# A change to a kernel

A Trainium2 kernel in raw Bass. Each change is traced through the code before it is run; then its result is given, and at the end why.

## The inputs

From the reference program:

~~~python
kernel_name = 'mk_flamingo_gated_d4_seqx_r4_61c94e'
~~~

The reference program's inputs, by name, type and shape:

~~~text
x: float32 [2, 1024, 256]
ctx_1024: float32 [2, 154, 256]
mask_BxS2_bk0: bool [2, 154]
g_xattn: float32 [4]
g_ffn: float32 [4]
L0_xattn_w_q: float32 [256, 256]
L0_xattn_w_k: float32 [256, 256]
L0_xattn_w_v: float32 [256, 256]
L0_ffn_Wr: float32 [256, 8]
L0_ffn_W1: float32 [8, 256, 1024]
L0_ffn_b1: float32 [8, 1024]
L0_ffn_W2: float32 [8, 1024, 256]
L0_ffn_b2: float32 [8, 256]
L1_xattn_ln_x_g: float32 [256]
L1_xattn_ln_x_b: float32 [256]
L1_xattn_ln_l_g: float32 [256]
L1_xattn_ln_l_b: float32 [256]
L1_xattn_q_gamma: float32 [64]
L1_xattn_k_gamma: float32 [64]
L1_xattn_W_q: float32 [256, 256]
L1_xattn_W_kv: float32 [256, 512]
L1_xattn_W_out: float32 [256, 256]
L1_xattn_b_out: float32 [256]
L1_ffn_W1: float32 [8, 256, 512]
L1_ffn_b1: float32 [8, 512]
L1_ffn_W3: float32 [8, 256, 512]
L1_ffn_b3: float32 [8, 512]
L1_ffn_W2: float32 [8, 512, 256]
L1_ffn_b2: float32 [8, 256]
L1_ffn_Wg: float32 [256, 8]
L1_ffn_bg: float32 [8]
L1_ffn_Wf: float32 [256, 256]
L1_ffn_bf: float32 [256]
L2_xattn_w_sim: float32 [768]
L2_xattn_b_sim: float32 [1]
L2_xattn_W_qv: float32 [1024, 256]
L2_xattn_b_qv: float32 [256]
L2_ffn_gate_w: float32 [8, 256]
L2_ffn_gate_b: float32 [8]
L2_ffn_rms_w: float32 [8]
L2_ffn_w1: float32 [8, 256, 512]
L2_ffn_b1: float32 [8, 512]
L2_ffn_w2: float32 [8, 512, 256]
L2_ffn_b2: float32 [8, 256]
L3_xattn_ln_g: float32 [256]
L3_xattn_ln_b: float32 [256]
L3_xattn_Wq: float32 [256, 1024]
L3_xattn_Wkv: float32 [256, 2048]
L3_xattn_Wm: float32 [256, 1024]
L3_xattn_Wo: float32 [1024, 256]
L3_xattn_bo: float32 [256]
L3_ffn_wg: float32 [32, 256]
L3_ffn_w1: float32 [32, 256, 256]
L3_ffn_w2: float32 [32, 256, 256]
L3_ffn_w3: float32 [32, 256, 256]
L3_ffn_sw1: float32 [256, 256]
L3_ffn_sw2: float32 [256, 256]
L3_ffn_sw3: float32 [256, 256]
~~~

## The kernel

This version passes the check below. Parts that the changes do not touch are left out, as marked.

~~~python
from contextlib import ExitStack, contextmanager
import concourse.bass as bass
from concourse import mybir
F32 = mybir.dt.float32
F32R = mybir.dt.float32r
I32 = mybir.dt.int32
U32 = mybir.dt.uint32
ALU = mybir.AluOpType
ACT = mybir.ActivationFunctionType
AX = mybir.AxisListType
P = 128
BATCH, SEQ, D = 2, 1024, 256
# ... lines 13 to 16 left out
CTX = 154
CTX_REST = CTX - P
CHUNKS = ((0, P), (P, CTX_REST))
EPS = 1e-5
TURN_BANKS = 4
class Steps:
    def __init__(self, engine, sem, first=0):
        self.engine, self.sem, self.first, self.n = engine, sem, first, 0
# ... lines 25 to 27 left out
    def wait(self):
        self.n += 1
        self.engine.wait_ge(self.sem, self.first + self.n)
# ... lines 31 to 43 left out
    for _ in range(3):
# ... lines 45 to 47 left out
def row_statistics(dve, chip, sem, first, source):
    with dve.Fori(0, TILES // 4) as i:
        for u in range(4):
            dve.bn_stats(tile_of(chip.stats, i * 4 + u), tile_of(source, i * 4 + u)).then_inc(sem, 1)
# ... lines 52 to 79 left out
def turn_act(act, chip, s, psum, scale=None, bias=None):
# ... lines 81 to 91 left out
class TurnSemaphores:
    def __init__(self, sem, stage):
        self.staged, self.turned, self.turned_read = sem(f"{stage}_staged"), sem(f"{stage}_turned"), sem(f"{stage}_turned_read")
def scope(nc, stack, stage, clear=True):
    def sb(name, shape, dtype=F32):
        return stack.enter_context(nc.sbuf_tensor(f"{stage}_{name}", shape, dtype))
    def psum(name, shape, dtype=F32):
        return stack.enter_context(nc.psum_tensor(f"{stage}_{name}", shape, dtype))
    semaphores = []
    def sem(name):
        semaphores.append(nc.alloc_semaphore(name=f"{stage}_{name}"))
        return semaphores[-1]
# ... lines 104 to 110 left out
class Chip:
    def __init__(self, nc, stack):
        sb, _, _ = scope(nc, stack, "chip", clear=False)
        self.x = sb("x", [P, TILES, D])
        self.xt = sb("xt", [P, DC, TOKENS])
        self.stage = sb("stage", [P, 2, D])
        self.stats = sb("stats", [P, TILES, 6])
        self.mean = sb("mean", [P, TILES])
        self.inv_std = sb("inv_std", [P, TILES])
        self.small_a = sb("small_a", [P, TILES])
        self.small_b = sb("small_b", [P, TILES])
        self.small_c = sb("small_c", [P, TILES])
        self.shift = sb("shift", [P, TILES])
        self.xn = sb("xn", [P, TILES, D])
        self.before = sb("before", [P, P])
        self.ident = sb("ident", [P, P])
        self.ones = sb("ones", [P, P])
        self.gates = sb("gates", [P, 8])
        self.ctx = sb("ctx", [P, BATCH, 2, D])
        self.ctxt = sb("ctxt", [P, DC, BATCH * CTX])
def setup(nc, chip, I):
    with ExitStack() as stack:
        sb, psum, sem = scope(nc, stack, "setup")
# ... lines 134 to 178 left out
        sb, psum, sem = scope(nc, stack, "l0a")
# ... lines 180 to 361 left out
        yield engine.snap(g, min_val=1, max_val=max_tiles)
# ... lines 363 to 367 left out
def l0_ffn(nc, chip, I):
    E, F = 8, 1024
# ... lines 370 to 372 left out
    MAX_TILES = TILES + E - 1
# ... lines 374 to 376 left out
    with ExitStack() as stack:
        sb, psum, sem = scope(nc, stack, "l0f")
# ... lines 379 to 397 left out
        (loaded, b_loaded, b2_loaded, zeroed, cleared, constants, norm_steps, b1_turned, b1_kept, routed, exped, chose, ranked, route_steps,
         placed, scattered, x_loaded, x_turned, x_kept, h_done, h_kept, y_done, y_kept, y_stored, added, y_free, passed) = (sem(n) for n in (
# ... lines 400 to 406 left out
        def load_expert(engine, e, u):
            engine.dma_start(w1[:, u, :, :], expert(I["L0_ffn_W1"], e).rearrange("(c p) f -> p c f", p=P)).then_inc(w_loaded[u], 16)
            engine.dma_start(w2[:, u, :, :], expert(I["L0_ffn_W2"], e).rearrange("(c p) d -> p c d", p=P)).then_inc(w_loaded[u], 16)
# ... lines 410 to 451 left out
        def _(pe):
# ... lines 453 to 475 left out
            with pe.Fori(0, E // 2) as i:
                for u in range(2):
                    pe.wait_ge(w_loaded[u], i * 32 + 32)
                    pe.sem_inc(passed, 1)
# ... lines 480 to 493 left out
        def _(act):
# ... lines 495 to 501 left out
            def run_expert(e, u, reload):
# ... lines 503 to 508 left out
                if reload:
                    done = act.snap(g, min_val=1, max_val=MAX_TILES + 1)
                    act.wait_ge(y_done, done)
# ... lines 512 to 560 left out
def l1_ffn(nc, chip, I):
    E, F, K = 8, 512, 2
    FC = F // P
    MAX_TILES = K * TILES + E - 1
# ... lines 565 to 567 left out
    with ExitStack() as stack:
        sb, psum, sem = scope(nc, stack, "l1f")
# ... lines 570 to 592 left out
        (loaded, b_loaded, b2_loaded, zeroed, cleared, constants, norm_steps, b_turned, b_kept, routed, exped, chose, ranked,
         route_steps, placed, scattered, x_loaded, x_turned, x_kept, h_done, h3_kept, h13_kept, h_kept, y_done, y_kept,
         y_stored, y_free, passed, mix_steps, mixed_turned, mixed_kept, out_done, added) = (sem(n) for n in (
# ... lines 596 to 603 left out
        def add_output(dve, t):
            dve.wait_ge(out_done, t + 1)
            dve.scalar_tensor_tensor(chip.x[:, t, :], p_h[:, 2 + t % 2, 0:D], chip.gates[:, 5:6], chip.x[:, t, :],
                                     ALU.mult, ALU.add).then_inc(added, 1)
        def load_expert(engine, e, u):
            engine.dma_start(w1[:, u, :, :], expert(I["L1_ffn_W1"], e).rearrange("(c p) f -> p c f", p=P)).then_inc(w_loaded[u], 16)
            engine.dma_start(w3[:, u, :, :], expert(I["L1_ffn_W3"], e).rearrange("(c p) f -> p c f", p=P)).then_inc(w_loaded[u], 16)
            engine.dma_start(w2[:, u, :, :], expert(I["L1_ffn_W2"], e).rearrange("(c p) d -> p c d", p=P)).then_inc(w_loaded[u], 16)
# ... lines 612 to 659 left out
        def _(pe):
# ... lines 661 to 683 left out
            with pe.Fori(0, E // 2) as i:
                for u in range(2):
                    pe.wait_ge(w_loaded[u], i * 48 + 48)
                    pe.sem_inc(passed, 1)
# ... lines 688 to 720 left out
        def _(act):
# ... lines 722 to 728 left out
            def run_expert(e, u, reload):
                with tiles_of_expert(act, tile_counts, e, g, MAX_TILES) as at:
                    act.wait_ge(y_done, at)
                    for first, end in ((0, 2), (2, 3), (3, 4)):
                        act.wait_ge(h13_kept, at * 4 + end)
                        act.activation(hidden[:, first:end, :], h13[:, first:end, :], ACT.Silu).then_inc(h_kept, 1)
                if reload:
                    done = act.snap(g, min_val=1, max_val=MAX_TILES + 1)
                    act.wait_ge(y_done, done)
# ... lines 738 to 816 left out
def l2_attention(nc, chip, I):
    with ExitStack() as stack:
        sb, psum, sem = scope(nc, stack, "l2a")
# ... lines 820 to 851 left out
        def _(pe):
# ... lines 853 to 896 left out
            pe.wait_ge(kept, 2 + TILES)
# ... lines 898 to 942 left out
        def _(pool):
            pool.sem_inc(kept, 2)
            pool.sem_inc(xhq_kept, 1)
            with pool.Fori(0, BATCH_TILES) as i:
                for u in range(BATCH):
                    pool.wait_ge(staged, i * 2 + (u + 1))
                    pool.tensor_copy(tile_of(chip.xn, i + u * BATCH_TILES), chip.stage[:, u, :]).then_inc(kept, 1)
# ... lines 950 to 962 left out
        def _(dve):
# ... lines 964 to 972 left out
            def normalize(i):
                for u in range(BATCH):
                    t = i + u * BATCH_TILES
                    dve.wait_ge(kept, i * 2 + (u + 1))
# ... lines 977 to 1016 left out
def l2_ffn(nc, chip, I):
    E, F = 8, 512
    FC = F // P
    BLOCK = 512
    BLOCKS = TOKENS // BLOCK
    with ExitStack() as stack:
        sb, psum, sem = scope(nc, stack, "l2f")
# ... lines 1024 to 1030 left out
        best, root, weight, other = (sb(n, [P, TILES]) for n in ("best", "root", "weight", "other"))
# ... lines 1032 to 1039 left out
        w_hi_made, w_lo_made, x_hi_made, x_lo_made, lo_made, passed = (sem(n) for n in ("w_hi_made", "w_lo_made", "x_hi_made", "x_lo_made", "lo_made", "passed"))
# ... lines 1041 to 1047 left out
        def pairs(engine, run):
# ... lines 1049 to 1065 left out
        def _(pool):
            with pool.Fori(0, E // 2) as i:
                for u in range(2):
                    pool.wait_ge(w_loaded[u], i * 32 + 32)
                    pool.wait_ge(y_done, i * (4 * BLOCKS) + (2 * (u + 1) * BLOCKS + 1))
                    pool.sem_inc(passed, 1)
                    pool.tensor_copy(w_hi[:, u, :, :], w[:, u, :, :]).then_inc(w_hi_made, 1)
        @block.tensor
        def _(pe):
# ... lines 1075 to 1088 left out
            def run(i, more):
                first = more
                def make_hidden(n):
# ... lines 1092 to 1098 left out
                    for f in range(FC):
                        pe.wait_ge(h_kept, at * FC + (f + 1))
                        for c in range(DC):
                            columns = slice(c * F + f * P, c * F + (f + 1) * P)
# ... lines 1103 to 1127 left out
        def _(act):
# ... lines 1129 to 1135 left out
            with act.Fori(0, E // 2) as i:
# ... lines 1137 to 1151 left out
        def _(dve):
# ... lines 1153 to 1173 left out
            inverse_root(dve, step, root[:], best[:], 1.0 / E, 1.1920929e-07, (weight[:], other[:]))
# ... lines 1175 to 1203 left out
            pairs(dve, run)
# ... lines 1205 to 1208 left out
            step(dve.tensor_scalar(other[:], weight[:], 1e-6, None, ALU.add))
            step(dve.reciprocal(other[:], other[:]))
            step(dve.tensor_tensor(weight[:], weight[:], other[:], ALU.mult))
            step(dve.tensor_scalar(weight[:], weight[:], chip.gates[:, 6:7], None, ALU.mult))
            with dve.Fori(0, TILES // 4) as i:
# ... lines 1214 to 1219 left out
KEY_CHUNKS = 10
BLOCK = 512
BLOCKS_PER_BATCH = SEQ // BLOCK
SLOTS_OF_UNIT = 2 * BLOCKS_PER_BATCH * KEY_CHUNKS
GROUPS = 4
# ... lines 1225 to 1230 stand in the diff
    if part == "kc":
        return slice(SEQ, KEYS)
    return slice(int(part[1]) * BLOCK, (int(part[1]) + 1) * BLOCK)
def head_rows(h):
    return (slice(0, HEAD), slice(HEAD, P)) if h == 0 else (slice(HEAD, P), slice(0, HEAD))
# ... lines 1236 to 1239 left out
class Uses:
    def __init__(self, names, done, read, maxima):
        self.names, self.done, self.read, self.maxima = names, done, read, maxima
    def bank(self, name):
        return self.names.index(name) % 2
    def done_with(self, name):
        return self.done + (self.names.index(name) + 1)
    def read_before(self, name):
        return self.read + self.names.index(name) // 2
    def read_with(self, name):
        return self.read + (self.names.index(name) // 2 + 1)
class Attention:
    def __init__(self, sb, psum, sem, projected, gate, split=False, out_t=None):
        self.gate, self.split = gate, split
        self.lag = 4 if split else 2
        self.pt_slots = 6 if split else 4
        self.exp_slots = 4
        self.prepares = 8 if split else 7
        self.q1 = sb("q1", [P, 2, 2, SEQ], F32R)
        self.q2 = sb("q2", [P, 2, 2, SEQ], F32R)
        self.k1 = sb("k1", [P, 2, 2, KEYS], F32R)
        self.k2 = sb("k2", [P, 2, 2, KEYS], F32R)
        self.v = sb("v", [P, 2, KEY_CHUNKS, 2, HEAD + 1], F32R if split else F32)
        self.pt = sb("pt", [P, 4, BLOCK])
        if split:
            self.v_lo = sb("v_lo", [P, 2, KEY_CHUNKS, 2, HEAD + 1], F32R)
            self.pt_hi, self.pt_lo = sb("pt_hi", [P, self.pt_slots, BLOCK], F32R), sb("pt_lo", [P, self.pt_slots, BLOCK], F32R)
            self.v_kept, self.lo_made = sem("v_kept"), sem("lo_made")
        self.maxima = sb("maxima", [P, 16])
        self.minus = sb("minus", [8, 8])
        self.out = sb("out", [P, 2, BLOCK])
        self.totals = sb("totals", [P, BLOCK // P])
        self.inverse = sb("inverse", [1, BLOCK])
        self.shared = sb("shared", [P, BLOCK])
        self.out_t = sb("out_t", [P, 2, SEQ]) if out_t is None else out_t
        self.banks = banks = psum("banks", [P, 6, 512])
        self.s_bank, self.st_bank, self.o_bank = banks[:, 0:3, :], banks[:, 3:5, :], banks[:, 5, :]
# ... lines 1277 to 1283 stand in the diff
        self.spread_done, self.ot_done, self.passed = sem("spread_done"), sem("ot_done"), sem("passed")
        self.parts = Q_PARTS + V_PARTS if projected else ()
        self.first_order = list(self.parts + ("nA", "nB"))
        if projected:
            self.order = list(Q_PARTS + V_PARTS + FIRST_OUT + ("nA",) + LAST_OUT + ("nB",))
        else:
            self.order = list(FIRST_OUT + ("nA",) + LAST_OUT + ("nB",))
        self.prologue = Uses(self.first_order, 0, 0, 0)
    def uses_before(self, unit):
        first, each = len(self.first_order), len(self.order)
        return unit * each + first, unit * (each // 2) + first // 2
    def cycle(self, unit):
        done, read = self.uses_before(unit)
# ... lines 1297 to 1309 stand in the diff
def attention_prepare(pool, chip, a):
    ones = lambda ap: pool.memset(ap.bitcast(F32), 1.0).then_inc(a.prepared, 1)
    zeros = lambda ap: pool.memset(ap.bitcast(F32), 0.0).then_inc(a.prepared, 1)
    ones(a.k2[HEAD:HEAD + 8, :, 0, :])
    zeros(a.k2[0:HEAD, :, 1, :])
    zeros(a.q2[0:HEAD, :, 1, :])
    pool.wait_ge(a.prepared, 2)
    ones(a.k2[0:8, :, 1, :])
    ones(a.v[:, :, :, :, HEAD:HEAD + 1])
    if a.split:
# ... lines 1320 to 1325 stand in the diff
    bank = a.side[:, uses.bank(name), :]
    if not (isinstance(unit, int) and uses is a.prologue and uses.read_before(name) == 0):
        pe.wait_ge(a.side_read[uses.bank(name)], uses.read_before(name))
    if name[0] == "n":
        h = "AB".index(name[1])
        pe.wait_ge(a.maxed, uses.maxima + 8 * (h + 1))
        ins = pe.transpose(bank[0:8, 0:P], a.maxima[:, h * 8:h * 8 + 8], chip.ident[:])
    elif name[0] == "o":
        t = int(name[1])
        if t == 0:
            pe.wait_ge(a.ot_done, number(unit, -3) + 3)
            project.w_out_ready(pe, unit, u)
# ... lines 1338 to 1361 stand in the diff
def score_slot(n):
    return 8 + 2 * n if n < 8 else 23 + (n - 8) * 13 // 7
def side_slots(projected):
    at = {}
    if projected:
        for j, name in enumerate(Q_PARTS + V_PARTS):
            at[name] = 2 + j
    for j, name in enumerate(FIRST_OUT):
        at[name] = 14 + 2 * j
# ... lines 1371 to 1386 stand in the diff
            pe.wait_ge(a.lo_made, unit * SLOTS_OF_UNIT + (n + 1 + a.exp_slots))
        else:
            pe.wait_ge(a.exped, unit * SLOTS_OF_UNIT + (n + 1 + 2))
        if c == 0:
            pe.wait_ge(a.o_kept, number(unit, n // 10))
        slot = n % a.pt_slots
        parts = ((a.v, a.pt_hi), (a.v_lo, a.pt_hi), (a.v, a.pt_lo)) if a.split else ((a.v, a.pt),)
        for k, (v, pt) in enumerate(parts):
            ins = pe.matmul(a.o_bank[0:HEAD + 1, :], v[0:rows, u, c, h, :], pt[0:rows, slot, :],
                            start=c == 0 and k == 0, stop=c == KEY_CHUNKS - 1 and k == len(parts) - 1)
        ins.then_inc(a.pv_done, 1)
    for n in range(SLOTS_OF_UNIT):
        b, h, c = n // 20, (n // 10) % 2, n % 10
        row, rows = key_chunk(c)
        pe.wait_ge(a.exped, unit * SLOTS_OF_UNIT + (n + 1))
        queries = slice(b * BLOCK, (b + 1) * BLOCK)
        second = second_rows(h)
        pe.matmul(a.st_bank[0:rows, n % 2, :], a.k1[:, u, h, row:row + rows], a.q1[:, u, h, queries], start=True, stop=False)
        pe.matmul(a.st_bank[0:rows, n % 2, :], a.k2[second, u, h, row:row + rows], a.q2[second, u, h, queries],
# ... lines 1406 to 1420 stand in the diff
        b, h, c = n // 20, (n // 10) % 2, n % 10
        row, rows = key_chunk(c)
        act.wait_ge(a.pv_done, unit * SLOTS_OF_UNIT + (n + 1))
# ... lines 1424 to 1429 stand in the diff
            act.activation(a.pt_hi[0:rows, n % a.pt_slots, :], a.st_bank[0:rows, n % 2, :], ACT.Exp, bias=bias, scale=scale)
        act.activation(a.pt[0:rows, n % 4, :], a.st_bank[0:rows, n % 2, :], ACT.Exp, bias=bias, scale=scale).then_inc(a.exped, 1)
        if following:
            for name, slot in slots.items():
                if slot == n and name in uses.names:
# ... lines 1435 to 1447 stand in the diff
    if name[0] == "v":
        j = int(name[1])
        for c in (2 * j, 2 * j + 1):
# ... lines 1451 to 1453 left out
        ins.then_inc(a.v_kept if a.split else a.side_read[uses.bank(name)], 1)
        return
    to, columns = (a.q1 if name[0] == "q" else a.k1), part_columns(name)
    for h in range(2):
        hi, _ = head_rows(h)
        act.copy(to[hi, u, h, columns], bank[hi, 0:columns.stop - columns.start]).then_inc(a.hi_kept, 1)
def keep_part_dve(dve, a, uses, name, unit, u):
    bank = a.side[:, uses.bank(name), :]
    if name[0] == "n":
        h = "AB".index(name[1])
        dve.wait_ge(a.side_done, uses.done_with(name))
        dve.tensor_tensor(a.q2[extra_rows(h), u, h, :].rearrange("p (t q) -> p t q", q=P),
                          bank[0:8, 0:P].unsqueeze(1).to_broadcast([8, 8, P]), spread(a.minus[:], P), ALU.mult
                          ).then_inc(a.side_read[uses.bank(name)], 1)
        return
    if name[0] == "v" and a.split:
# ... lines 1470 to 1476 left out
        ins.then_inc(a.side_read[uses.bank(name)], 1)
    if name not in Q_PARTS:
        return
    columns = part_columns(name)
    dve.wait_ge(a.hi_kept, unit * 10 + 2 * (Q_PARTS.index(name) + 1))
    for h in range(2):
        hi, other = head_rows(h)
        source = a.q1 if name[0] == "q" else a.k1
        out = a.q2[hi, u, h, columns] if name[0] == "q" else a.k1[other, u, h, columns]
        ins = dve.tensor_tensor(out, bank[hi, 0:columns.stop - columns.start], source[hi, u, h, columns].bitcast(F32), ALU.subtract)
    ins.then_inc(a.side_read[uses.bank(name)], 1)
def add_output(dve, chip, a, uses, name, u):
    t = int(name[1]) + u * BATCH_TILES
    dve.wait_ge(a.side_done, uses.done_with(name))
    dve.scalar_tensor_tensor(chip.x[:, t, :], a.side[:, uses.bank(name), 0:D], a.gate, chip.x[:, t, :],
                             ALU.mult, ALU.add).then_inc(a.side_read[uses.bank(name)], 1)
def largest(dve, a, unit, n):
    banks = a.s_bank if unit is not None else a.first_banks[n % 2]
    dve.wait_ge(a.scored, (n + 1) if unit is None else unit * 16 + (n + 1))
    dve.tensor_reduce(a.maxima[:, n:n + 1], banks.rearrange("p a b -> p (a b)")[:, 0:KEYS], AX.X, ALU.max).then_inc(a.maxed, 1)
# ... lines 1497 to 1509 stand in the diff
            if project.dve is not None:
                project.dve(dve, unit + 1, 1 - u, n)
# ... lines 1512 to 1514 left out
        if a.split:
            slot, rows = n % a.pt_slots, key_chunk(n % 10)[1]
            dve.wait_ge(a.exped, unit * SLOTS_OF_UNIT + (n + 1 + 2))
# ... lines 1518 to 1527 left out
def invert_group(dve, a, k, g):
    dve.wait_ge(a.moved, k * 16 + 16)
    dve.reciprocal(a.totals[:], a.totals[:]).then_inc(a.inverted, 1)
def scale_group(pool, a, k, g, parity):
    pool.wait_ge(a.ot_done, k + 2)
    pool.wait_ge(a.returned, k * 16 + 16)
    pool.sem_inc(a.passed, 1)
    pool.partition_broadcast(a.shared[0:HEAD, :], a.inverse[:], channels=HEAD).then_inc(a.spread_done, 1)
    pool.wait_ge(a.spread_done, k + 2)
    pool.sem_inc(a.passed, 1)
# ... lines 1538 to 1553 stand in the diff
        extra("v4")
    move_totals(sp, a, number(unit, 1), 1)
    if extra is not None:
        extra("o7")
    move_totals(sp, a, number(unit, 2), 2)
def attention_start_act(act, chip, a):
    act.wait_ge(a.prepared, a.prepares)
# ... lines 1561 to 1563 left out
        ins = act.copy(a.out[HEAD:HEAD + 1, 1, n * P:(n + 1) * P], chip.ones[HEAD:HEAD + 1, :])
    ins.then_inc(a.o_kept, 1)
def attention_end(sp, dve, pool, a, last):
    k = number(last, 3)
    if sp is not None:
        move_totals(sp, a, k, 3)
    if dve is not None:
# ... lines 1571 to 1595 stand in the diff
        for m in range(8):
# ... lines 1597 to 1611 stand in the diff
    pool.tensor_tensor(chip.x[:], chip.x[:], gb.unsqueeze(1).to_broadcast([P, TILES, D]), ALU.add).then_inc(gb_made, 1)
def normalize_first_act(act, chip, sem, xn_made):
    act.wait_ge(sem, NORM_STEPS + 1)
# ... lines 1615 to 1626 left out
def l1_attention(nc, chip, I):
    PAIRS = 2
    INNER = 2 * HEAD * PAIRS
    HEADS = 2 * PAIRS
# ... lines 1631 to 1633 left out
    with ExitStack() as kept_stack:
        sb, _, sem = scope(nc, kept_stack, "l1a")
        k_t = sb("k_t", [P, PAIRS, BATCH * KEYS])
        v_all = sb("v_all", [P, TILES + CT, INNER])
        wo = sb("wo", [P, PAIRS, D])
# ... lines 1639 to 1643 left out
        with ExitStack() as stack:
            sb, psum, sem = scope(nc, stack, "l1p")
            w = sb("w", [P, DC, 3 * INNER])
            rows_in, columns = sb("rows_in", [10, P]), sb("columns", [P, 10])
# ... lines 1648 to 1654 left out
            banks, pt, pc = psum("banks", [P, 4, 512]), psum("pt", [P, 2, 512]), psum("pc", [P, 2, 512])
            pq, pv = banks[:, 0:2, :], banks[:, 2:4, :]
# ... lines 1657 to 1667 left out
            def _(sp):
                for k, name in enumerate(("ln_x_g", "ln_x_b", "ln_l_g", "ln_l_b")):
                    sp.dma_start(rows_in[2 * k:2 * k + 2, :], I["L1_xattn_" + name].rearrange("(c p) -> c p", p=P)).then_inc(loaded, 16)
                for k, name in enumerate(("q_gamma", "k_gamma")):
# ... lines 1672 to 1687 left out
            def _(pe):
# ... lines 1689 to 1691 left out
                for b in range(BATCH):
                    for c, (row, rows) in enumerate(CHUNKS):
# ... lines 1694 to 1697 left out
                turn_pe(pe, chip, turn, banks)
# ... lines 1699 to 1711 left out
                for t in range(TILES + CT):
# ... lines 1713 to 1716 left out
                    if t < TILES:
                        source, at, first = chip.xt, t * P, 0
                    else:
                        source, at, first = ctxn_t, (t - TILES) // 2 * CTX + CHUNKS[t % 2][0], INNER
# ... lines 1721 to 1736 left out
            def _(act):
                act.wait_ge(rows_turned, 1)
                act.copy(columns[:], pt[:, 0, 0:10]).then_inc(rows_kept, 1)
# ... lines 1740 to 1746 left out
                for k in range(CT):
# ... lines 1748 to 1750 left out
                    for c in range(DC):
                        ins = act.activation(ctxn_t[:, c, at:at + rows], pt[:, k % 2, c * P:c * P + rows], ACT.Identity,
                                             bias=columns[:, 2 + c:3 + c], scale=columns[:, c:c + 1])
# ... lines 1754 to 1762 left out
                for t in range(TILES + CT):
                    rows, bank = tile_rows(t), t % 2
                    act.wait_ge(qk_turned, t + 1)
                    if t < TILES:
                        b, at = t // BATCH_TILES, t % BATCH_TILES * P
                        act.mul(q_t[:, :, t * P:(t + 1) * P], pt[:, bank, 0:INNER].rearrange("p (j q) -> p j q", j=PAIRS),
                                columns[:, 8:9]).then_inc(q_kept, 1)
                    else:
                        b, at = (t - TILES) // 2, SEQ + CHUNKS[t % 2][0]
                    act.mul(k_t[:, :, b * KEYS + at:b * KEYS + at + rows],
                            pt[:, bank, INNER:2 * INNER].rearrange("p (j q) -> p j q", j=PAIRS)[:, :, 0:rows], columns[:, 9:10]
# ... lines 1774 to 1810 left out
        with ExitStack() as stack:
            sb, psum, sem = scope(nc, stack, "l1a2")
            a = Attention(sb, psum, sem, projected=False, gate=chip.gates[:, 1:2],
                                  out_t=chip.xn[:, 0:8, :].rearrange("p (u t) d -> p u (t d)", u=2))
            lo_kept = sem("lo_kept")
            mask = Mask(row=mask_row, ones=mask_ones, columns=mask_columns)
            block = stack.enter_context(nc.Block())
            def source_of(name, pair, b):
                columns = part_columns(name)
                if name[0] == "q":
                    return q_t[:, pair, b * SEQ + columns.start:b * SEQ + columns.stop]
                return k_t[:, pair, b * KEYS + columns.start:b * KEYS + columns.stop]
            def keep_hi_act(act, unit, u, n):
                if 2 <= n < 7:
                    name = Q_PARTS[n - 2]
                    to = a.q1 if name[0] == "q" else a.k1
                    for h in range(2):
                        hi, _ = head_rows(h)
                        act.copy(to[hi, u, h, part_columns(name)], source_of(name, unit // 2, u)[hi]).then_inc(a.hi_kept, 1)
# ... lines 1830 to 1836 left out
            def keep_lo_dve(dve, unit, u, n):
# ... lines 1838 to 1840 left out
                dve.wait_ge(a.hi_kept, unit * 10 + 2 * (n - 1))
                for h in range(2):
                    hi, other = head_rows(h)
                    columns = part_columns(name)
                    hi_values = (a.q1 if name[0] == "q" else a.k1)[hi, u, h, columns].bitcast(F32)
                    out = a.q2[hi, u, h, columns] if name[0] == "q" else a.k1[other, u, h, columns]
# ... lines 1847 to 1853 stand in the diff
            @block.tensor
            def _(pe):
                pe.sem_inc(a.pv_done, a.pt_slots)
                pe.wait_ge(wo_loaded, 16)
                first_maxima_pe(pe, chip, a, project, mask)
# ... lines 1859 to 1866 stand in the diff
                for n in range(8):
                    keep_hi_act(act, 0, 0, n)
                attention_units(act, PAIRS, lambda unit, u, following: attention_act(
                    act, a, unit, u, uses_of(unit, following), SCALE, project, mask, following))
            @block.vector
            def _(dve):
                dve.wait_ge(a.prepared, a.prepares)
                for n in range(8):
                    keep_lo_dve(dve, 0, 0, n)
                first_maxima_dve(dve, a)
# ... lines 1877 to 1883 stand in the diff
                attention_prepare(pool, chip, a)
# ... lines 1885 to 1896 stand in the diff
    INNER = 2 * HEAD * PAIRS
    SCALE = HEAD ** -0.5
    with ExitStack() as stack:
        sb, psum, sem = scope(nc, stack, "l3a")
# ... lines 1901 to 1905 left out
        a = Attention(sb, psum, sem, projected=True, gate=chip.gates[:, 3:4], split=True)
# ... lines 1907 to 1910 left out
        def load_weights(sp, pair):
            for k, (name, at) in enumerate((("L3_xattn_Wq", 0), ("L3_xattn_Wkv", 0), ("L3_xattn_Wkv", INNER), ("L3_xattn_Wm", 0))):
                sp.dma_start(w[:, k, :, :], I[name].rearrange("(c p) n -> p c n", p=P)[:, :, bass.ds(pair * P + at, P)]).then_inc(w_loaded, 16)
        def load_w_out(sp, pair):
            sp.dma_start(wo[:], I["L3_xattn_Wo"][bass.ds(pair * P, P), :]).then_inc(wo_loaded, 16)
        def project_pe(pe, bank, name, unit, u):
            if name == "q0" and u == 0:
                first = isinstance(unit, int) and unit == 0
# ... lines 1919 to 1930 left out
            if name == "kc":
                out, source, at, k = bank[:, 0:CTX], chip.ctxt, u * CTX, 3
            else:
                out, source, at = bank[:, 0:BLOCK], chip.xt, base + int(name[1]) * BLOCK
            for c in range(DC):
                ins = pe.matmul(out, w[:, k, c, :], source[:, c, at:at + out.shape[1]], start=c == 0, stop=c == DC - 1)
# ... lines 1937 to 1943 stand in the diff
            sp.dma_start(ln_rows[0:DC, :], I["L3_xattn_ln_g"].rearrange("(c p) -> c p", p=P)).then_inc(loaded, 16)
            sp.dma_start(ln_rows[DC:2 * DC, :], I["L3_xattn_ln_b"].rearrange("(c p) -> c p", p=P)).then_inc(loaded, 16)
# ... lines 1946 to 1952 stand in the diff
                        return
# ... lines 1954 to 1968 stand in the diff
            pe.sem_inc(a.pv_done, a.pt_slots)
            pe.wait_ge(loaded, 48)
            pe.transpose(a.side[:, 0, 0:2 * DC], ln_rows[:], chip.ident[0:2 * DC, 0:2 * DC]).then_inc(ln_turned, 1)
            turn_pe(pe, chip, turn, a.banks)
            pe.wait_ge(turn.turned_read, TILES)
            pe.wait_ge(wo_loaded, 16)
            first_maxima_pe(pe, chip, a, project)
# ... lines 1976 to 1983 stand in the diff
            act.wait_ge(ln_turned, 1)
            act.copy(ln[:], a.side[:, 0, 0:2 * DC]).then_inc(ln_kept, 1)
            act.wait_ge(ln_kept, 1)
            normalize_first_act(act, chip, norm_steps, xn_made)
            turn_act(act, chip, turn, a.banks, scale=ln[:, 0:DC], bias=ln[:, DC:2 * DC])
            for name in a.parts:
                keep_part_act(act, a, a.prologue, name, 0, 0)
            attention_units(act, PAIRS, lambda unit, u, following: attention_act(
                act, a, unit, u, (a.cycle if following else a.last)(unit), SCALE, project, following=following))
        @block.vector
        def _(dve):
# ... lines 1995 to 1998 left out
            dve.wait_ge(a.prepared, a.prepares)
            dve.wait_ge(gb_made, 2)
            dve.sem_inc(a.lo_made, a.exp_slots)
            for name in a.parts:
                keep_part_dve(dve, a, a.prologue, name, 0, 0)
            first_maxima_dve(dve, a)
# ... lines 2005 to 2011 stand in the diff
            attention_prepare(pool, chip, a)
            add_bias_pool(pool, chip, xn_made, gb_made, gb[:])
            pool.wait_ge(gb_made, 2)
# ... lines 2015 to 2022 stand in the diff
    G, KEPT_GROUPS = 8, 4
    FC = F // P
    CAP = TOKENS * K * 5 // (E * 4)
    SLOTS_USED = E * CAP
    PIECES = ((0, P), (P, P), (2 * P, CAP - 2 * P))
# ... lines 2028 to 2032 left out
    with ExitStack() as stack:
        sb, psum, sem = scope(nc, stack, "l3f")
# ... lines 2035 to 2066 left out
        def slot_rows(slots, rows, e, u):
            last, n = PIECES[2]
            return ((slots[bass.ds(e * CAP, 2 * P), :].rearrange("(t p) d -> p t d", p=P), rows[:, u, 0:2, :]),
                    (slots[bass.ds(e * CAP + last, n), :], rows[0:n, u, 2, :]))
# ... lines 2071 to 2073 left out
        def experts(engine, run):
            with engine.Fori(0, E // 2 - 1) as i:
# ... lines 2076 to 2306 left out
        _, _, sem = scope(nc, stack, "store")
# ... lines 2308 to 2315 left out
        chip = Chip(nc, stack)
# ... lines 2317 to 2331 left out
    arrays, I = {}, {}
# ... lines 2333 to 2335 left out
        I[name] = nc.dram_tensor(f"in_{name}", a.shape, mybir.dt.from_np(a.dtype), kind="ExternalInput").ap()
# ... lines 2337 to 2340 left out
~~~

## The check

Each version is built for the chip and then run in the instruction-level simulator with its race detector on. The run must end, and the outputs must be finite and agree with the reference within bounds. A version can fail by a data race, a semaphore race, a deadlock, NaN or inf, wrong values, a read of memory that it has not written, or a refusal by the build. The simulator fills memory that was never written with NaN and refuses most reads of bytes that still belong to an earlier tile.

## Change 1, to the kernel above

~~~diff
--- before.py
+++ after.py
@@ -1225,6 +1225,7 @@
 Q_PARTS = ("q0", "q1", "k0", "k1", "kc")
 V_PARTS = ("v0", "v1", "v2", "v3", "v4")
 FIRST_OUT, LAST_OUT = ("o0", "o1", "o2", "o3"), ("o4", "o5", "o6", "o7")
+OWN_FIRST, OWN_LAST = ("e0", "e1", "e2", "e3"), ("e4", "e5", "e6", "e7")
 def key_chunk(c):
     return c * P, min(P, KEYS - c * P)
 def part_columns(part):
@@ -1277,7 +1278,8 @@
         self.first_banks = (banks[:, 0:3, :], banks[:, 3:6, :])
         self.side = psum("side", [P, 2, 512])
         self.side_read = [sem("side_read0"), sem("side_read1")]
-        self.prepared, self.side_done, self.hi_kept, self.dup_kept = sem("prepared"), sem("side_done"), sem("hi_kept"), sem("dup_kept")
+        self.prepared, self.side_done, self.hi_kept = sem("prepared"), sem("side_done"), sem("hi_kept")
+        self.q_doubled, self.k_doubled = sem("q_doubled"), sem("k_doubled")
         self.scored, self.maxed, self.st_done, self.exped = sem("scored"), sem("maxed"), sem("st_done"), sem("exped")
         self.pv_done, self.o_kept, self.moved = sem("pv_done"), sem("o_kept"), sem("moved")
         self.inverted, self.returned, self.row_returned = sem("inverted"), sem("returned"), sem("row_returned")
@@ -1297,13 +1299,14 @@
         return Uses(self.order, done, read, unit * 16 + 16)
     def last(self, unit):
         done, read = self.uses_before(unit)
-        return Uses(list(FIRST_OUT + LAST_OUT), done, read, 0)
+        return Uses(list(FIRST_OUT + LAST_OUT + OWN_FIRST), done, read, 0)
     def epilogue(self, unit):
         done, read = self.uses_before(unit)
-        return Uses(list(FIRST_OUT + LAST_OUT), done + 8, read + 4, 0)
+        return Uses(list(OWN_LAST), done + 12, read + 6, 0)
 class Projection:
-    def __init__(self, pe, act, dve, kept, w_out_ready, w_out):
-        self.pe, self.act, self.dve, self.kept, self.w_out_ready, self.w_out = pe, act, dve, kept, w_out_ready, w_out
+    def __init__(self, pe, act, dve, kept, keys_ready, w_out_ready, w_out):
+        self.pe, self.act, self.dve, self.kept, self.keys_ready = pe, act, dve, kept, keys_ready
+        self.w_out_ready, self.w_out = w_out_ready, w_out
 class Mask:
     def __init__(self, row, ones, columns):
         self.row, self.ones, self.columns = row, ones, columns
@@ -1320,6 +1323,8 @@
         zeros(a.v_lo[:, :, :, :, HEAD:HEAD + 1])
     zeros(a.out_t[:, 1, :])
     pool.tensor_scalar(a.minus[:], chip.ident[0:8, 0:8], -1.0, None, ALU.mult).then_inc(a.prepared, 1)
+def is_first(unit):
+    return isinstance(unit, int) and unit == 0
 def number(unit, g):
     return unit * GROUPS + (g + 1)
 def side_pe(pe, chip, a, uses, name, unit, u, project):
@@ -1338,24 +1343,30 @@
         if t == 4:
             pe.wait_ge(a.ot_done, number(unit, -1) + 3)
         ins = pe.matmul(bank[:, 0:D], a.out_t[:, 1 - u, t * P:(t + 1) * P], project.w_out(unit), start=True, stop=True)
+    elif name[0] == "e":
+        t = int(name[1])
+        if t % 4 == 0:
+            pe.wait_ge(a.ot_done, number(unit, 1 if t == 0 else 3) + 3)
+            project.w_out_ready(pe, unit + 1, 1 - u)
+        ins = pe.matmul(bank[:, 0:D], a.out_t[:, u, t * P:(t + 1) * P], project.w_out(unit + 1), start=True, stop=True)
     else:
         ins = project.pe(pe, bank, name, unit, u)
     ins.then_inc(a.side_done, 1)
-def scores_pe(pe, a, unit, u, n, mask):
+def scores_pe(pe, a, unit, u, n, mask, uses, project):
     h, t = n // 8, n % 8
-    hi, _ = head_rows(h)
     banks = a.s_bank if unit is not None else a.first_banks[n % 2]
     if n == 0:
-        pe.wait_ge(a.hi_kept, 10 if unit is None else unit * 10 + 10)
+        project.keys_ready(pe, 0 if unit is None else unit, uses)
+        pe.wait_ge(a.q_doubled, 64 if unit is None else unit * 64 + 64)
     if unit is not None:
         pe.wait_ge(a.maxed, unit * 16 + n)
     elif n >= 2:
         pe.wait_ge(a.maxed, n - 1)
-    lhs = a.q1[hi, u, h, t * P:(t + 1) * P]
+    lhs = a.q1[:, u, h, t * P:(t + 1) * P]
     for c in range(3):
         at, end = c * BLOCK, min((c + 1) * BLOCK, KEYS)
         masked = mask is not None and c == 2
-        ins = pe.matmul(banks[:, c, 0:end - at], lhs, a.k1[hi, u, h, at:end], start=True, stop=not masked)
+        ins = pe.matmul(banks[:, c, 0:end - at], lhs, a.k1[:, u, h, at:end], start=True, stop=not masked)
         if masked:
             ins = pe.matmul(banks[:, c, 0:end - at], mask.ones[0:1, :], mask.row[0:1, u * CTX:(u + 1) * CTX], start=False, stop=True)
     ins.then_inc(a.scored, 1)
@@ -1371,16 +1382,18 @@
     at["nA"], at["nB"] = 24, 38
     for j, name in enumerate(LAST_OUT):
         at[name] = 28 + 2 * j
+    for j, name in enumerate(OWN_FIRST):
+        at[name] = 36 + j
     return at
 def attention_pe(pe, chip, a, unit, u, uses, project, mask=None, following=True):
     slots = side_slots(bool(a.parts))
-    pe.wait_ge(a.dup_kept, unit * 10 + 10)
+    pe.wait_ge(a.k_doubled, unit * 96 + 96)
     before = uses.read
     for bank in range(2):
         pe.wait_ge(a.side_read[bank], before)
     if project.kept is not None:
         project.kept(pe, unit)
-    def multiply_values(n):
+    def multiply_values(unit, u, n):
         b, h, c = n // 20, (n // 10) % 2, n % 10
         row, rows = key_chunk(c)
         if a.split:
@@ -1406,15 +1419,18 @@
                   start=False, stop=True).then_inc(a.st_done, 1)
         for name, slot in slots.items():
             if slot == n and name in uses.names:
-                side_pe(pe, chip, a, uses, name, unit, u if name[0] == "o" else 1 - u, project)
+                side_pe(pe, chip, a, uses, name, unit, u if name[0] in "oe" else 1 - u, project)
         if following:
             for m in range(16):
                 if score_slot(m) == n:
-                    scores_pe(pe, a, unit + 1, 1 - u, m, mask)
+                    scores_pe(pe, a, unit + 1, 1 - u, m, mask, uses, project)
         if n >= a.lag:
-            multiply_values(n - a.lag)
-    for n in range(SLOTS_OF_UNIT - a.lag, SLOTS_OF_UNIT):
-        multiply_values(n)
+            multiply_values(unit, u, n - a.lag)
+        elif not is_first(unit):
+            multiply_values(unit - 1, 1 - u, SLOTS_OF_UNIT + n - a.lag)
+    if not following:
+        for n in range(SLOTS_OF_UNIT - a.lag, SLOTS_OF_UNIT):
+            multiply_values(unit, u, n)
 def attention_act(act, a, unit, u, uses, scale, project, mask=None, following=True):
     slots = side_slots(bool(a.parts))
     for n in range(SLOTS_OF_UNIT):
@@ -1424,6 +1440,8 @@
         act.wait_ge(a.st_done, unit * SLOTS_OF_UNIT + (n + 1))
         if n % 10 == a.lag and n > 10:
             keep_group(act, a, unit, n // 10 - 1)
+        if n == a.lag and not is_first(unit):
+            keep_group(act, a, unit - 1, GROUPS - 1)
         bias = mask.columns[0:rows, u * 2 + c - 8:u * 2 + c - 7] if mask is not None and c >= 8 else 0.0
         if a.split:
             act.wait_ge(a.lo_made, unit * SLOTS_OF_UNIT + (n + 1))
@@ -1435,13 +1453,14 @@
                     keep_part_act(act, a, uses, name, unit + 1, 1 - u)
             if project.act is not None:
                 project.act(act, unit + 1, 1 - u, n)
-    keep_group(act, a, unit, GROUPS - 1)
+    if not following:
+        keep_group(act, a, unit, GROUPS - 1)
 def keep_group(act, a, unit, g):
     act.wait_ge(a.pv_done, unit * SLOTS_OF_UNIT + (10 * (g + 1) + a.pt_slots))
     act.wait_ge(a.ot_done, number(unit, g) + 1)
     act.copy(a.out[0:HEAD + 1, g % 2, :], a.o_bank[0:HEAD + 1, :]).then_inc(a.o_kept, 1)
 def keep_part_act(act, a, uses, name, unit, u):
-    if name[0] in "no":
+    if name[0] in "noe":
         return
     bank = a.side[:, uses.bank(name), :]
     act.wait_ge(a.side_done, uses.done_with(name))
@@ -1497,13 +1516,14 @@
 def attention_dve(dve, chip, a, unit, u, uses, project, following=True):
     slots = side_slots(bool(a.parts))
     for n in range(SLOTS_OF_UNIT):
-        g, k = (3 if n < 10 else n // 10 - 1), number(unit, n // 10 - 1)
-        if n % 10 == (4 if n < 10 else 7 if a.split else 6):
-            invert_group(dve, a, k, g)
+        if n == 12:
+            invert_group(dve, a, number(unit, -1), 3)
+        if n > 10 and n % 10 == (7 if a.split else 6):
+            invert_group(dve, a, number(unit, n // 10 - 1), n // 10 - 1)
         for name, slot in slots.items():
             if slot == n and name in uses.names:
-                if name[0] == "o":
-                    add_output(dve, chip, a, uses, name, 1 - u)
+                if name[0] in "oe":
+                    add_output(dve, chip, a, uses, name, 1 - u if name[0] == "o" else u)
                 else:
                     keep_part_dve(dve, a, uses, name, unit + 1, 1 - u)
         if following:
@@ -1538,16 +1558,13 @@
     b, (hi, _) = g // 2, head_rows(g % 2)
     pool.tensor_tensor(a.out_t[hi, parity, b * BLOCK:(b + 1) * BLOCK], a.out[0:HEAD, g % 2, :], a.shared[0:HEAD, :],
                        ALU.mult).then_inc(a.ot_done, 1)
-def attention_pool(pool, a, unit, u, following=True):
+def attention_pool(pool, a, unit, u):
     scale_group(pool, a, number(unit, -1), 3, 1 - u)
-    if following:
-        pool.wait_ge(a.ot_done, number(unit, -1) + 3)
-        pool.sem_inc(a.passed, 1)
-        double_parts(pool, a, unit + 1, 1 - u)
-    pool.wait_ge(a.dup_kept, unit * 10 + (20 if following else 10))
     for g in range(GROUPS - 1):
         scale_group(pool, a, number(unit, g), g, u)
-def attention_sync(sp, a, unit, u, extra=None):
+def attention_sync(sp, a, unit, u, following=True, extra=None):
+    if following:
+        double_parts(sp, a, unit + 1, 1 - u)
     move_totals(sp, a, number(unit, -1), 3)
     move_totals(sp, a, number(unit, 0), 0)
     if extra is not None:
@@ -1571,25 +1588,23 @@
         invert_group(dve, a, k, 3)
     if pool is not None:
         scale_group(pool, a, k, 3, 1)
-def double_parts(pool, a, unit, u):
+def double_parts(sp, a, unit, u):
     for j, name in enumerate(Q_PARTS):
-        pool.wait_ge(a.hi_kept, unit * 10 + 2 * (j + 1))
-        pool.sem_inc(a.passed, 1)
+        sp.wait_ge(a.hi_kept, unit * 10 + 2 * (j + 1))
         columns = part_columns(name)
         for h in range(2):
             hi, other = head_rows(h)
             if name[0] == "q":
-                out, source = a.q1[other, u, h, columns], a.q1[hi, u, h, columns]
+                sp.dma_start(a.q1[other, u, h, columns].bitcast(F32), a.q1[hi, u, h, columns].bitcast(F32)).then_inc(a.q_doubled, 16)
             else:
-                out, source = a.k2[hi, u, h, columns], a.k1[hi, u, h, columns]
-            pool.tensor_copy(out, source.bitcast(F32)).then_inc(a.dup_kept, 1)
+                sp.dma_start(a.k2[hi, u, h, columns].bitcast(F32), a.k1[hi, u, h, columns].bitcast(F32)).then_inc(a.k_doubled, 16)
 def first_maxima_pe(pe, chip, a, project, mask=None):
     pe.wait_ge(a.prepared, a.prepares)
     for name in a.parts:
         side_pe(pe, chip, a, a.prologue, name, 0, 0, project)
     for h in range(2):
         for m in range(8):
-            scores_pe(pe, a, None, 0, 8 * h + m, mask)
+            scores_pe(pe, a, None, 0, 8 * h + m, mask, a.prologue, project)
         side_pe(pe, chip, a, a.prologue, "n" + "AB"[h], 0, 0, project)
 def first_maxima_dve(dve, a):
     for h in range(2):
@@ -1597,15 +1612,15 @@
             largest(dve, a, None, 8 * h + m)
         keep_part_dve(dve, a, a.prologue, "n" + "AB"[h], 0, 0)
 def attention_units(engine, pairs, cycle):
+    units = BATCH * pairs
+    cycle(0, 0, True)
     if pairs > 2:
-        with engine.Fori(0, pairs - 1) as i:
-            for u in range(BATCH):
-                cycle(i * BATCH + u, u, True)
-    else:
-        for u in range(BATCH):
-            cycle(u, u, True)
-    cycle(BATCH * (pairs - 1), 0, True)
-    cycle(BATCH * (pairs - 1) + 1, 1, False)
+        with engine.Fori(0, pairs - 2) as i:
+            cycle(i * BATCH + 1, 1, True)
+            cycle(i * BATCH + 2, 0, True)
+    cycle(units - 3, 1, True)
+    cycle(units - 2, 0, True)
+    cycle(units - 1, 1, False)
 def add_bias_pool(pool, chip, xn_made, gb_made, gb):
     pool.wait_ge(gb_made, 1)
     pool.wait_ge(xn_made, TILES)
@@ -1847,7 +1862,8 @@
                     ins = dve.tensor_tensor(out, source_of(name, unit // 2, u)[hi], hi_values, ALU.subtract)
                 ins.then_inc(lo_kept, 1)
             project = Projection(
-                pe=None, act=keep_hi_act, dve=keep_lo_dve, kept=lambda pe, unit: pe.wait_ge(lo_kept, unit * 5 + 5),
+                pe=None, act=keep_hi_act, dve=keep_lo_dve, kept=None,
+                keys_ready=lambda pe, unit, uses: pe.wait_ge(lo_kept, unit * 5 + 5),
                 w_out_ready=lambda pe, unit, u: None,
                 w_out=lambda unit: wo[:, max(unit - 1, 0) // 2, :])
             uses_of = lambda unit, following: (a.cycle if following else a.last)(unit)
@@ -1859,8 +1875,8 @@
                 attention_units(pe, PAIRS, lambda unit, u, following: attention_pe(
                     pe, chip, a, unit, u, uses_of(unit, following), project, mask, following))
                 last = BATCH * PAIRS - 1
-                for name in FIRST_OUT + LAST_OUT:
-                    side_pe(pe, chip, a, a.epilogue(last), name, last + 1, 0, project)
+                for name in OWN_LAST:
+                    side_pe(pe, chip, a, a.epilogue(last), name, last, 1, project)
             @block.scalar
             def _(act):
                 attention_start_act(act, chip, a)
@@ -1877,7 +1893,7 @@
                 attention_units(dve, PAIRS, lambda unit, u, following: attention_dve(
                     dve, chip, a, unit, u, uses_of(unit, following), project, following))
                 attention_end(None, dve, None, a, BATCH * PAIRS - 1)
-                for name in FIRST_OUT + LAST_OUT:
+                for name in OWN_LAST:
                     add_output(dve, chip, a, a.epilogue(BATCH * PAIRS - 1), name, 1)
             @block.gpsimd
             def _(pool):
@@ -1885,12 +1901,12 @@
                 pool.wait_ge(a.prepared, a.prepares)
                 pool.sem_inc(a.spread_done, 1)
                 pool.sem_inc(a.ot_done, 2)
-                double_parts(pool, a, 0, 0)
-                attention_units(pool, PAIRS, lambda unit, u, following: attention_pool(pool, a, unit, u, following))
+                attention_units(pool, PAIRS, lambda unit, u, following: attention_pool(pool, a, unit, u))
                 attention_end(None, None, pool, a, BATCH * PAIRS - 1)
             @block.sync
             def _(sp):
-                attention_units(sp, PAIRS, lambda unit, u, following: attention_sync(sp, a, unit, u))
+                double_parts(sp, a, 0, 0)
+                attention_units(sp, PAIRS, lambda unit, u, following: attention_sync(sp, a, unit, u, following))
                 attention_end(sp, None, None, a, BATCH * PAIRS - 1)
 def l3_attention(nc, chip, I):
     PAIRS = 8
@@ -1937,7 +1953,10 @@
             return ins
         def w_out_ready(pe, unit, u):
             pe.wait_ge(wo_loaded, unit * 8 + (16 + 8 * u))
-        project = Projection(pe=project_pe, act=None, dve=None, kept=None, w_out_ready=w_out_ready,
+        def keys_ready(pe, unit, uses):
+            for name in ("k1", "kc"):
+                pe.wait_ge(a.side_read[uses.bank(name)], uses.read_with(name))
+        project = Projection(pe=project_pe, act=None, dve=None, kept=None, keys_ready=keys_ready, w_out_ready=w_out_ready,
                                   w_out=lambda unit: wo[:])
         @block.sync
         def _(sp):
@@ -1946,7 +1965,7 @@
             sp.dma_start(gb[:], I["L3_xattn_bo"].partition_broadcast(P)).then_inc(loaded, 16)
             load_weights(sp, 0)
             load_w_out(sp, 0)
-            def cycle(unit, u, following, pair, following_pair):
+            def cycle(unit, u, following, pair):
                 uses = (a.cycle if following else a.last)(unit)
                 def extra(name):
                     if u == 1:
@@ -1954,15 +1973,18 @@
                     if name == "o7":
                         sp.wait_ge(a.side_done, uses.done_with("o7"))
                         load_w_out(sp, pair)
-                    elif following_pair:
+                    elif not (isinstance(pair, int) and pair == PAIRS - 1):
                         sp.wait_ge(a.side_done, uses.done_with("v4"))
                         load_weights(sp, pair + 1)
-                attention_sync(sp, a, unit, u, extra)
-            with sp.Fori(0, PAIRS - 1) as i:
-                for u in range(BATCH):
-                    cycle(i * BATCH + u, u, True, i, True)
-            cycle(BATCH * (PAIRS - 1), 0, True, PAIRS - 1, False)
-            cycle(BATCH * (PAIRS - 1) + 1, 1, False, PAIRS - 1, False)
+                attention_sync(sp, a, unit, u, following, extra)
+            double_parts(sp, a, 0, 0)
+            cycle(0, 0, True, 0)
+            with sp.Fori(0, PAIRS - 2) as i:
+                cycle(i * BATCH + 1, 1, True, None)
+                cycle(i * BATCH + 2, 0, True, i + 1)
+            cycle(BATCH * PAIRS - 3, 1, True, None)
+            cycle(BATCH * PAIRS - 2, 0, True, PAIRS - 1)
+            cycle(BATCH * PAIRS - 1, 1, False, None)
             attention_end(sp, None, None, a, BATCH * PAIRS - 1)
         @block.tensor
         def _(pe):
@@ -1976,8 +1998,8 @@
             attention_units(pe, PAIRS, lambda unit, u, following: attention_pe(
                 pe, chip, a, unit, u, (a.cycle if following else a.last)(unit), project, following=following))
             last = BATCH * PAIRS - 1
-            for name in FIRST_OUT + LAST_OUT:
-                side_pe(pe, chip, a, a.epilogue(last), name, last + 1, 0, project)
+            for name in OWN_LAST:
+                side_pe(pe, chip, a, a.epilogue(last), name, last, 1, project)
         @block.scalar
         def _(act):
             attention_start_act(act, chip, a)
@@ -2005,7 +2027,7 @@
             attention_units(dve, PAIRS, lambda unit, u, following: attention_dve(
                 dve, chip, a, unit, u, (a.cycle if following else a.last)(unit), project, following=following))
             attention_end(None, dve, None, a, BATCH * PAIRS - 1)
-            for name in FIRST_OUT + LAST_OUT:
+            for name in OWN_LAST:
                 add_output(dve, chip, a, a.epilogue(BATCH * PAIRS - 1), name, 1)
         @block.gpsimd
         def _(pool):
@@ -2015,8 +2037,7 @@
             pool.wait_ge(a.prepared, a.prepares)
             pool.sem_inc(a.spread_done, 1)
             pool.sem_inc(a.ot_done, 2)
-            double_parts(pool, a, 0, 0)
-            attention_units(pool, PAIRS, lambda unit, u, following: attention_pool(pool, a, unit, u, following=following))
+            attention_units(pool, PAIRS, lambda unit, u, following: attention_pool(pool, a, unit, u))
             attention_end(None, None, pool, a, BATCH * PAIRS - 1)
 def l3_ffn(nc, chip, I):
     E, F, K = 32, 256, 4
~~~

### Trace

1. The diff, in order.
   - Names `e0`..`e7` are added. `dup_kept` becomes `q_doubled` and `k_doubled`. `last` gets 12 names and `epilogue` 4.
   - `keys_ready` is added, and `is_first` too. `side_pe` gains an "e" branch.
   - `scores_pe` contracts over all 128 rows of `q1` and `k1`.
   - `attention_pe` moves the last `lag` value products of a unit into the next unit. `attention_act` moves the keep of group 3 to `n == a.lag` of the next unit.
   - `attention_dve` inverts the previous group 3 at n=12. Pool loses `double_parts`, which becomes SP DMAs.
   - `attention_units` and the L3 sync loop peel unit 0. The epilogues use `OWN_LAST`.

2. Unit cover. With 8 pairs: unit 0, then `Fori(0, 6)` gives 1..12, then 13, 14, 15. With 2 pairs: 0, 1, 2, 3. Parities are 0,1,0,... in both. In SP the pairs are 0 at unit 0, i+1 at units 2..12 and 7 at unit 14. `load_weights` of pair+1 therefore loads 1..7, and `extra` returns first when u is 1, so `None` is never used. The cover is right.

3. `wo_loaded`: one starting load plus one at each of units 0, 2, ..., 14 makes 9, or 144. The "e" branch at unit 15 calls `w_out_ready(pe, 16, 0)`, which waits for 128+16=144. That is met, and the loaded weights are pair 7.

4. Side-bank counts. In `last` the names sit at indices 0..11, with slots 14..20, 28..34 and 36..39 in the same order. Each bank is read 6 times, and the epilogue starts at done+12, read+6. `e0` waits for `number(15,1)+3`, so groups 0 and 1 are scaled. `e4` waits for group 3. DVE adds to batch u for "e". The counts agree.

5. Are the doubled rows written before the scores read them? q has 2 parts x 2 heads x 16 = 64, and k has 3 x 2 x 16 = 96. The waits are `unit * 64 + 64` and `unit * 96 + 96`. Each waits for the full total, and the next unit's DMAs need `hi_kept` from ACT slots that follow the PE wait. `k1[other]` is the low part. L3 waits `side_read` through k1 and kc, and L1 waits `lo_kept` at unit*5+5. DVE itself waited `hi_kept`, so the high halves are covered too. The DMA has F32 on both sides by bitcast, so there is no cast, and SBUF to SBUF from SP is legal. This closes.

6. Could the moved work deadlock? Split case, lag 4. PE at n=3 issues product 39 of the previous unit. At n=4 PE issues the score matmul and then product 0, which waits `o_kept >= unit*4+1`. ACT at n=4 waits `st_done` for that score matmul, then keeps group 3 once `pv_done` reaches unit*40+6. Product 39 was already issued, so this proceeds. SP waits `hi_kept` up to slot 6 and then moves group 3. DVE inverts it at 12. PE slot 8 waits for q doubling, which needs ACT slots 2 and 3. At unit 15, `e3` at 39 needs DVE slot 37, which needs group 2, kept at ACT slot 34. No cycle appears.

7. Values `v`: previous-unit products at PE n=0..3 read `v[:, 1-u]`, and in L3 `v0` is projected at slot 7 behind them on PE, so the rewrite is ordered by `side_done`. In L1 the copies into `a.v` stand in left-out lines and are not judged.

8. The probability buffers. A product reads `slot = n % a.pt_slots`, and ACT writes `a.pt_hi[0:rows, n % a.pt_slots, :]`, with n local to the unit (0..39).
   - L1 has 4 slots and 40 % 4 = 0, so the sequence continues over the border. ACT at n waits for the product of four slots earlier, which is the slot's last reader.
   - L3 has 6 slots, and 40 % 6 = 4, so the slot sequence restarts out of step. Products 36, 37, 38 and 39 read slots 0, 1, 2 and 3. The next unit's exponentials n=0, 1, 2, 3 write the same slots.

9. What holds ACT at n=0 of unit 1 in L3?
   - `act.wait_ge(a.pv_done, unit * SLOTS_OF_UNIT + (n + 1))` waits for 41. `pv_done` began with 6 from `pe.sem_inc(a.pv_done, a.pt_slots)`, so only 35 products, 0..34, are required. Product 36 reads slot 0 and is not among them.
   - `a.st_done` at 41 names the first score matmul of unit 1.
   - `a.lo_made` at 41, less 4 initial, means that low parts through index 36 are made. That gates on DVE's reads of the probabilities, not PE's.
   
   Before the change the trailing loop issued products 36..39 ahead of unit 1's score matmul on PE. The Trainium skill's TensorE page says MATMULs start and complete in program order, so `st_done` 41 covered them. Now the score matmul at n=0 comes first and `multiply_values(unit - 1, 1 - u, 36)` follows it in the same iteration. `st_done` covers nothing of product 36.

10. Does another wait close it? `keep_group(act, a, unit - 1, GROUPS - 1)` waits for all 40 products, but only at n=4, after writes n=0..3. For n=1, `pv_done` 42 requires products through 35, while slot 1 is read by 37. For n=2 it requires through 36, with 38 reading. For n=3 it requires through 37, with 39 reading. `st_done` at n=1 follows product 36 on PE, still not 37. Every one of the four writes lacks an edge to its reader. `pt_lo` has the same 6 slots; its exact indexing is partly left out.

11. Ranking. The unordered pair is the ACT write of `pt_hi` slots 0..3 against PE reads by the previous unit's products 36..39. It exists at every L3 unit border on any schedule. Overwritten probabilities would also give wrong values, but the race detector should see the pair first. L1 shows no earlier fault in the printed lines. The forecast is a data race in L3 attention at the start of unit 1.

Verdict before the run: it fails with a data race (chance of passing: 4 in 100).

### Result

The version failed with a data race.

~~~text
RaceCondition: Single-core race (core 0)
WRITE(l3a_pt_hi) without proper synchronization with prior op READ(l3a_pt_hi) which is PE instruction #5765, but this WRITE is only synchronized with PE instructions through #5763.
Prior Instruction I-11051 :  PE Matmult out=[dt.float32@l3a_banks_set+2560:[[3072, 65], [1, 512]]] in=[dt.float32r@l3a_pt_hi_set:[[3072, 128], [1, 512]], dt.float32r@l3a_v_lo_set+845:[[2600, 128], [1, 65]]] start_tensor_calc=False stop_tensor_calc=False tile_size=(128, 128) tile_position=(0, 0) 
Current Instruction I-13766 : ACT Activation wait:S[l3a_lo_made]>=R[Activation_tmp_13761] out=[dt.float32r@l3a_pt_hi_set:[[3072, 128], [1, 512]]] in=[dt.float32@l3a_banks_set+1536:[[3072, 128], [1, 512]], 0, 0.125, 0] func=ActivationFunctionType.Exp 
Prior Instruction Traceback:
  File 
~~~

## Trying a fix

Steps 8 to 10 found this fault. ACT I-13766 writes l3a_pt_hi slot 0 while PE #5765, Matmult I-11051, still reads it with l3a_v_lo; ACT is synchronized only through PE #5763. The traceback is cut. A repair must keep slot reuse in step across units. Five slots divide 40 and still cover the lag of four.

~~~diff
--- before.py
+++ after.py
@@ -1254,5 +1254,5 @@
         self.gate, self.split = gate, split
         self.lag = 4 if split else 2
-        self.pt_slots = 6 if split else 4
+        self.pt_slots = 5 if split else 4
         self.exp_slots = 4
         self.prepares = 8 if split else 7
~~~

Slot n is now last read by product n-5, across borders too. PE issues that product before score matmul n, whose `st_done` ACT already waits for, so no new deadlock should arise. The `lo_made` wait covers DVE's read. The starting increment and `keep_group` follow `a.pt_slots`, and the buffers shrink. L1 is untouched. The risk is a left-out line that assumes six slots, or a later L3 fault that this one hid. Chance of passing: 86 in 100.

The patched version passed the check.

The pass confirms the cure and shows no later fault in the simulator; the patched version was not run on a chip. Product n-5 precedes score matmul n on PE, so the patch adds little order. It gives up one slot of `pt_hi` and one of `pt_lo` and keeps the whole change. `a.pt_slots` carries the mend to `pt_lo`, whose exact indexing stands partly in left-out lines. The try rested on no left-out line assuming six slots, and the pass bears that out. It said that a repair must keep slot reuse in step; that is one way, and a larger `pv_done` count at n=0 to 3, enough to cover products 36 to 39, would order those reads too.

## Why change 1 failed

The deciding rule comes from the code: the `pv_done` wait frees the slot of `pt_slots` products earlier, which holds at a unit border only if `pt_slots` divides 40. Before the change the trailing loop hid the mismatch, since products 36 to 39 stood ahead of the next unit's first score matmul. A chip would be exposed too: the Trainium skill's overview calls unsynchronised access to the same memory a real hazard.

The trace in hindsight. The forecast of a data race at the L3 unit border was right, and steps 8 and 9 decided it. A recount gives the same numbers: 9 loads give 144, the doubling totals are 64 and 96, and product 39 is issued at n=3. The patched version's pass supports the deadlock check of step 6 and settles step 7's doubt about `a.v` in L1 as far as the simulator sees. Step 7 left the L1 copies unjudged and step 10 left the exact indexing of `pt_lo` open, because lines are left out, and both said so.

To carry over. When the tail of one unit's work is moved behind the start of the next, check whether the length of a ring indexed by a unit-local counter divides the unit's length, and recount which readers the ring's wait and the in-order engine's wait still cover.
